# A change to a kernel

A Trainium2 kernel in raw Bass. Each change is traced through the code before it is run; then its result is given, and at the end why.

## The inputs

From the reference program:

~~~python
kernel_name = 'mk_conv_attn_hybrid_d2_conv_nhwc256_r4_ce2d47'
~~~

The reference program's inputs, by name, type and shape:

~~~text
x: float32 [32, 56, 56, 64]
L0_conv_qkv_w: float32 [192, 64]
L0_conv_qkv_b: float32 [192]
L0_conv_conv3_w: float32 [64, 1, 3, 3]
L0_conv_conv5_w: float32 [64, 1, 5, 5]
L0_conv_conv7_w: float32 [64, 1, 7, 7]
L0_conv_ffn_in_w: float32 [64, 64]
L0_conv_ffn_out_w: float32 [64, 64]
L0_conv_ln_g: float32 [64]
L0_conv_ln_b: float32 [64]
L1_attn_W_ih: float32 [64, 64]
L1_attn_W_hh: float32 [64, 64]
L1_attn_b_ih: float32 [64]
L1_attn_b_hh: float32 [64]
L1_ffn_Wr: float32 [64, 8]
L1_ffn_br: float32 [8]
L1_ffn_ln_g: float32 [8, 64]
L1_ffn_ln_b: float32 [8, 64]
L1_ffn_W1: float32 [8, 64, 256]
L1_ffn_b1: float32 [8, 256]
L1_ffn_W2: float32 [8, 256, 64]
L1_ffn_b2: float32 [8, 64]
~~~

## The kernel

This version passes the check below. Parts that the changes do not touch are left out, as marked.

~~~python
from contextlib import ExitStack
import concourse.bass as bass
from concourse import mybir
F32 = mybir.dt.float32
F32R = mybir.dt.float32r
BF16 = mybir.dt.bfloat16
ALU = mybir.AluOpType
ACT = mybir.ActivationFunctionType
AX = mybir.AxisListType
IMAGES, SIDE, CH = 32, 56, 64
WS = 7
TOK = WS * WS
HEADS, HD = 4, 16
EXPERTS, HID = 8, 256
LN_EPS = 1e-5
PAD = 64
GROUP = 2
CHUNKS = 4 * GROUP
CW = 8 * TOK
UNITS = 4 * CHUNKS
PAIRS = 2 * UNITS
ROWS2 = 2 * TOK
HW2 = CW * 2
HALVES = IMAGES * 2
BIG = 3.0e38
OFF = 2 * WS - 1
ITERS = IMAGES // GROUP
WLOADS = 32
# ... lines 29 to 35 stand in the diff
GROWS = PARTS * 2 * EXPERTS
WINDOW = 128 + 2 * GC - 2
CONSTS = 2 * 128 + WINDOW + 128 * GC + HEADS + EXPERTS
# ... lines 39 to 42 left out
    def upto(self, i, n):
        return i * (self.per * self.step) + (PRIME + n) * self.step
def constants():
# ... lines 46 to 51 left out
    for part in range(2):
        for j in range(2):
            c[64 * j:64 * j + 64, 256 + 2 * GC - 2 + 32 * part + j] = 1.0 / CH
            for k in range(GC):
                lo = 256 + WINDOW + 128 * k + 64 * j
# ... lines 57 to 71 left out
def program(nc, A, ctx):
# ... lines 73 to 75 left out
    def sem(name, per=1, step=1):
        s = Sem(ctx.enter_context(nc.semaphore(name)), per, step)
        all_sems.append(s)
        return s
    PS = ctx.enter_context(nc.psum_tensor("banks", [128, 8, 512], F32))
    def bank(b):
# ... lines 82 to 88 stand in the diff
    centre = const[:, 128:256]
    mean_rows = const[:, 256:256 + WINDOW]
    rows_back = const[:, 256 + WINDOW:256 + WINDOW + 128 * GC]
    headmask = const[:, CONSTS - 12:CONSTS - 8]
    rank = const[0:ROWS2, CONSTS - 8:CONSTS]
# ... lines 94 to 109 left out
    b_r = sa("b_r", [ROWS2, 2 * EXPERTS])
# ... lines 111 to 115 left out
    k_heads = sa("k_heads", [128, 2, 8, HEADS, TOK])
# ... lines 117 to 122 left out
    xo = sa("xo", [128, PAIRS, CH])
    xoT = sa("xoT", [128, CHUNKS * CW])
# ... lines 125 to 132 left out
    lg = sa("lg", [ROWS2, 2 * UNITS, EXPERTS])
    oh1 = sa("oh1", [ROWS2, 2 * UNITS, EXPERTS])
    gate3 = sa("gate3", [ROWS2, UNITS, PARTS, 2 * EXPERTS], BF16)
    ident_b = sa("ident_b", [128, 128], BF16)
    r_small = sa("r_small", [128, 8, 2 * UNITS])
    mx = sa("mx", [128, 2, 8])
    tT = [xT[:, c // 4, c % 4, :, 0:TOK] for c in range(CHUNKS)]
    z1 = xoT
    t2 = ffn_u
    dev = xoT
    th = xn
    lg_rows = sq[:, 0, :]
    var_rows = [t[0:2 * GC].rearrange("p a b -> p (a b)")[:, 0:CW] for t in (lg, oh1)]
# ... lines 146 to 154 stand in the diff
    raw3, raw5, raw7 = lg[0:CH, 0:2, :], lg[0:CH, 8:12, :], lg[0:CH, 16:23, :]
    raw3 = raw3.rearrange("p a b -> p (a b)")[:, 0:9]
# ... lines 157 to 162 left out
    w1 = sm("w1", [128, EXPERTS, HID])
# ... lines 164 to 172 left out
    gatel = sm("gatel", [GROWS, 2, HW2], BF16)
# ... lines 174 to 183 left out
    passed = sem("passed")
# ... lines 185 to 192 left out
    x_loaded = sem("x_loaded", 8 * GROUP, 16)
    rows_done = sem("rows_done", 1)
    xt_mm = sem("xt_mm", 8)
    xt_done = sem("xt_done", 8)
# ... lines 197 to 200 left out
    k_done = sem("k_done", CHUNKS)
    kh_done = sem("kh_done", CHUNKS)
    v_done = sem("v_done", CHUNKS)
    v_swapped = [sem(f"v_swapped{k}", CHUNKS, 16) for k in range(2)]
    vh_done = sem("vh_done", CHUNKS)
    s_mm = sem("s_mm", UNITS)
    max_done = sem("max_done", UNITS)
    sub_done = sem("sub_done", UNITS)
    exp_done = sem("exp_done", UNITS)
    pt_mm = sem("pt_mm", UNITS)
    pt_done = sem("pt_done", UNITS)
    o_mm = sem("o_mm", UNITS)
    rden_done = sem("rden_done", UNITS)
    o_done = sem("o_done", UNITS)
    conv_mm = sem("conv_mm", 8)
    conv_done = sem("conv_done", 8)
    xot_mm = sem("xot_mm", CHUNKS)
# ... lines 218 to 221 left out
    d_mm = [sem(f"d_mm{n}", CHUNKS) for n in range(3)]
    sq_done = [sem(f"sq_done{n}", CHUNKS) for n in range(3)]
    dev_done = [sem(f"dev_done{n}", CHUNKS) for n in range(3)]
# ... lines 225 to 230 left out
    mul_done = [sem(f"mul_done{n}", CHUNKS) for n in range(3)]
    h_mm = sem("h_mm", CHUNKS)
    h_done = sem("h_done", CHUNKS)
    t2_done = sem("t2_done", CHUNKS)
    vrow_done = sem("vrow_done", GRP)
    vt_mm = sem("vt_mm", 1)
    zsd_done = sem("zsd_done", 1)
    lgr_mm = sem("lgr_mm", 1)
# ... lines 239 to 245 stand in the diff
    gt_done = sem("gt_done", CHUNKS)
    t2_stored = sem("t2_stored", CHUNKS, 16)
    xn_stored = [sem(f"xn_stored{k}", CHUNKS // 2, 16) for k in range(2)]
    gate_stored = sem("gate_stored", 4, 16)
    E = EXPERTS
# ... lines 251 to 254 left out
    half_in = [sem(f"half_in{k}", 3, 16) for k in range(2)]
    hi_done = sem("hi_done", C2)
    xs_done = sem("xs_done", C2)
    wr_mm = sem("wr_mm", C2 * E)
    wr_done = sem("wr_done", C2 * E)
    a_mm = sem("a_mm", C2 * E * 2)
    g_done = sem("g_done", C2 * E * 2)
    y_mm = sem("y_mm", C2 * E)
    yw_done = sem("yw_done", C2 * E)
    acc_done = sem("acc_done", C2 * E)
    ot_mm = sem("ot_mm", C2)
    ot_done = sem("ot_done", C2)
# ... lines 267 to 272 stand in the diff
    def end_of_phase1(eng):
        eng.drain().then_inc(phase1_end.h, 1)
        eng.wait_ge(phase1_end.h, PRIME + 5)
    @block.sync
    def _(sp):
        count = [0]
        def load(dst, src):
            sp.dma_start(dst, src).then_inc(wloaded.h, 16)
            count[0] += 1
        load(const[:], A["const"])
        sp.wait_ge(zeroed.h, PRIME + 2)
        for s in range(2):
            lo, hi = 64 * s, 64 * s + 64
# ... lines 286 to 302 left out
        for dst, name in ((raw3, "conv3f"), (raw5, "conv5f"), (raw7, "conv7f")):
            sp.dma_start(dst, A[name]).then_inc(taps_in.h, 16)
        def load_x(image0):
            for m in range(GROUP):
                for s in range(2):
                    for r in range(2):
                        for u in range(2):
                            sp.dma_start(x_in[TOK * r:TOK * r + TOK, m, s, u].rearrange("p w k -> p (w k)"),
                                         x_v[image0 + m, s, r, u]).then_inc(x_loaded.h, 16)
        load_x(0)
        sp.wait_ge(taps_step.h, PRIME + 6)
        sp.dma_start(taps_dram.rearrange("x c n -> c x n"), spread.rearrange("p x u v -> p x (u v)")
                     ).then_inc(taps_saved.h, 16)
        sp.wait_ge(taps_saved.h, PRIME + 16)
        sp.wait_ge(zeroed.h, PRIME + 2)
        for s in range(2):
            for y in range(WS):
# ... lines 320 to 329 stand in the diff
                sp.wait_ge(v_done.h, v_done.upto(i, c + 1))
                for j in range(2):
# ... lines 332 to 337 stand in the diff
                             t2[:, c * CW:c * CW + CW]).then_inc(t2_stored.h, 16)
            for c in range(CHUNKS):
# ... lines 340 to 355 stand in the diff
            sp.dma_start(dst, src).then_inc(m_wloaded.h, 16)
            count[0] += 1
        for s in range(2):
            lo, hi = 64 * s, 64 * s + 64
            mload(w1[lo:hi], A["W1"].rearrange("e k h -> k e h"))
            mload(b2[lo:hi], A["b2T"])
            mload(ge[lo:hi], A["ln_geT"])
            mload(be[lo:hi], A["ln_beT"])
# ... lines 364 to 366 left out
        mload(sel[:], A["sel"])
        assert count[0] == MLOADS
# ... lines 369 to 375 stand in the diff
        def m_iteration(i, following):
            for c in range(C2):
                sp.wait_ge(ot_done.h, ot_done.upto(i, c + 1))
                for s in range(2):
                    sp.dma_start(out_v[i, c, s], ot[TOK * s:TOK * s + TOK, c % 2, :]).then_inc(out_stored[c % 2].h, 16)
                if following and c % 2 == 1:
                    sp.wait_ge(wr_mm.h, wr_mm.upto(i, (c + 1) * E))
                    sp.sem_inc(passed.h, 1)
                    sp.wait_ge(xs_done.h, xs_done.upto(i, c + 2))
# ... lines 385 to 388 left out
        for k in range(2):
            sp.wait_ge(out_stored[k].h, out_stored[k].upto(IMAGES, 0))
    @block.gpsimd
    def _(pool):
        for s in all_sems:
            pool.sem_inc(s.h, PRIME * s.step)
# ... lines 395 to 397 left out
        nc.gpsimd.memset(xT[:], 0.0)
        nc.gpsimd.memset(rs_parts[:].bitcast(F32), 0.0)
# ... lines 400 to 405 stand in the diff
            part = v_heads[64 * k:64 * k + 64].rearrange("p a w h s i d -> p (a w h s) i d")
            last = nc.gpsimd.memset(part[:, :, k, HD:HD + 1], 20.0)
        last.then_inc(zeroed.h, 1)
        pool.wait_ge(zeroed.h, PRIME + 3)
        def settle():
            pool.sem_inc(passed.h, 1)
        def copy(out, src):
            return nc.gpsimd.tensor_scalar(out, src, 1.0, 1.0, ALU.mult, ALU.mult)
        def heads_of_k(i, c):
            if c:
                pool.wait_ge(vh_done.h, vh_done.upto(i, c))
# ... lines 417 to 423 stand in the diff
                last = nc.gpsimd.tensor_scalar(k_heads[:, c % 2, :, h, :], k_sb[:, 0], headmask[:, h:h + 1], 1.0,
                                               ALU.mult, ALU.mult)
            last.then_inc(kh_done.h, 1)
        def heads_of_v(i, c):
            pool.wait_ge(kh_done.h, kh_done.upto(i, c + 1))
            pool.wait_ge(v_done.h, v_done.upto(i, c + 1))
            pool.wait_ge(o_mm.h, o_mm.upto(i, 4 * (c - 1)))
            if c == 0:
                pool.wait_ge(conv_mm.h, conv_mm.upto(i, 0))
            settle()
            for j in range(2):
                p = slice(64 * j, 64 * j + 64)
                for s in range(2):
                    copy(v_heads[p, c % 2, :, :, s, j, 0:HD],
                         v_tok[p, c % 2, :, s, :].rearrange("p q (h d) -> p q h d", h=HEADS))
# ... lines 439 to 462 stand in the diff
            pool.wait_ge(acc_done.h, acc_done.upto(i, max(0, (c - 1) * E + 3)))
            if c % 2 == 0:
                pool.wait_ge(half_in[k].h, half_in[k].upto(i + (c == C2), 3))
            pool.wait_ge(a_mm.h, a_mm.upto(i, 2 * E * (c - 1)))
# ... lines 467 to 478 left out
        def m_iteration(i, following):
            for c in range(C2):
                for e in range(E):
# ... lines 482 to 491 left out
                    nc.gpsimd.tensor_tensor(acc[:, c % 2, :], yw[:, n % 4, :], other, ALU.add
                                            ).then_inc(acc_done.h, 1)
                    if e == 2 and (c + 1 < C2 or following):
# ... lines 495 to 497 left out
            m_iteration(i, True)
        m_iteration(IMAGES - 1, False)
# ... lines 500 to 511 stand in the diff
            last.then_inc(xt_done.h, 1)
        def evacuate_qk(i, c):
# ... lines 514 to 516 left out
            for s in range(2):
                p = slice(64 * s, 64 * s + 64)
                last = nc.scalar.activation(q_diag[p, c % 2, :, s, 0:TOK], src[p], ACT.Identity,
                                            bias=bq[p], scale=HD ** -0.5)
# ... lines 521 to 523 left out
            nc.scalar.activation(k_sb[:, 0].rearrange("p w t -> p (w t)"), bank(1)[:, 0:CW], ACT.Identity,
                                 bias=bk).then_inc(k_done.h, 1)
        def exponential(i, u):
            act.wait_ge(sub_done.h, sub_done.upto(i, u + 1))
            v = probs[:, u % 3].rearrange("p h j k -> p (h j) k")[:, :, 0:TOK]
            nc.scalar.activation(v, v, ACT.Exp).then_inc(exp_done.h, 1)
        def evacuate_pt(i, u):
            act.wait_ge(pt_mm.h, pt_mm.upto(i, u + 1))
            act.wait_ge(o_mm.h, o_mm.upto(i, u - 1))
            nc.scalar.activation(probsT[:, u % 2, :], bank(4 + u % 2), ACT.Copy).then_inc(pt_done.h, 1)
        def deviations(i, n, c):
            bias = lnb_c if n == 1 else 0.0
            act.wait_ge(d_mm[n].h, d_mm[n].upto(i, c + 1))
# ... lines 537 to 540 left out
            if n == 0 and c == 0:
                act.wait_ge(lgt_mm.h, lgt_mm.upto(i, 0))
            d = bank(c % 2)[:, 0:CW]
            nc.scalar.activation(sq[:, c % 2, :], d, ACT.Square, bias=bias).then_inc(sq_done[n].h, 1)
            nc.scalar.activation(dev[:, c * CW:c * CW + CW], d, ACT.Identity if n == 1 else ACT.Copy, bias=bias
                                 ).then_inc(dev_done[n].h, 1)
        def root(i, n, grp):
            act.wait_ge(var_mm[n].h, var_mm[n].upto(i, GC * grp + GC))
            act.wait_ge(rs_done[(n - 1) % 3].h, rs_done[(n - 1) % 3].upto(i, (grp + 1) if n else grp + 1 - GRP))
            v = bank(2 + grp)[:, 0:CW]
            if n < 2:
                nc.scalar.activation(sd[:, grp, :], v, ACT.Sqrt, bias=eps_c).then_inc(sd_done[n].h, 1)
# ... lines 553 to 563 stand in the diff
                    evacuate_qk(i, u // 4 + 1)
                if u < UNITS:
# ... lines 566 to 574 stand in the diff
            for k in range(CHUNKS + 2):
                if k < CHUNKS:
# ... lines 577 to 580 left out
                        act.wait_ge(xn_stored[k].h, xn_stored[k].upto(i, 0))
                    nc.scalar.activation(th[:, k % 2, :], bank(4 + k % 2)[:, 0:CW], ACT.Tanh, scale=0.5
# ... lines 583 to 593 stand in the diff
                    c = k - 1
                    act.wait_ge(h_mm.h, h_mm.upto(i, c + 1))
                    act.wait_ge(t2_done.h, t2_done.upto(i, c - 3))
                    nc.scalar.activation(hid[:, (c % 4) * CW:(c % 4) * CW + CW], bank(4 + c % 2)[:, 0:CW], ACT.Tanh,
# ... lines 598 to 600 left out
                if k == CHUNKS:
                    root(i, 2, 0)
            root(i, 2, 1)
# ... lines 604 to 621 stand in the diff
            for c in range(C2):
                for e in range(E):
                    for m in range(2):
                        n = (c * E + e) * 2 + m
                        act.wait_ge(a_mm.h, a_mm.upto(i, n + 1))
                        act.wait_ge(y_mm.h, y_mm.upto(i, c * E + e - 1))
# ... lines 628 to 632 left out
    def _(dve):
        steps = [0]
        def step(ins):
            steps[0] += 1
            ins.then_inc(prepared.h, 1)
# ... lines 638 to 641 left out
        for n, (raw, size) in enumerate(((raw7, 7), (raw5, 5), (raw3, 3))):
            lo = (OFF - size) // 2
            dve.wait_ge(taps_step.h, PRIME + n + 1)
            part = grid[:, lo:lo + size, lo:lo + size]
            nc.vector.scalar_tensor_tensor(part, raw.rearrange("p (a b) -> p a b", b=size), 0.25 * 0.2, part,
                                           ALU.mult, ALU.add).then_inc(taps_step.h, 1)
        dve.wait_ge(taps_step.h, PRIME + 4)
        mid = grid[:, WS - 1:WS, WS - 1:WS]
        nc.vector.tensor_scalar(mid, mid, 1.0, None, ALU.add).then_inc(taps_step.h, 1)
# ... lines 651 to 684 left out
        def normalise(i, u):
            dve.wait_ge(o_mm.h, o_mm.upto(i, u + 1))
            o = bank(6 + u % 2)[:, 0:4 * 68].rearrange("p (h s j d) -> p h s j d", h=HEADS, s=2, j=2)
            if u == 0:
                dve.wait_ge(xt_mm.h, xt_mm.upto(i, 8))
# ... lines 690 to 700 left out
        def inverse_deviation(i, n, grp):
            dve.wait_ge(sd_done[n].h, sd_done[n].upto(i, grp + 1))
            nc.vector.reciprocal(rs[:, grp, :], sd[:, grp, :]).then_inc(rs_done[n].h, 1)
            dve.wait_ge(rs_done[n].h, rs_done[n].upto(i, grp + 1))
            if n:
                dve.wait_ge(bc_mm[n - 1].h, bc_mm[n - 1].upto(i, GC * grp + GC))
            else:
                dve.wait_ge(bc_mm[2].h, bc_mm[2].upto(i, GC * (grp + 1 - GRP)))
# ... lines 709 to 713 left out
        def scale(i, n, c):
            cols = slice(c * CW, c * CW + CW)
            dve.wait_ge(bc_mm[n].h, bc_mm[n].upto(i, c + 1))
            dve.wait_ge(dev_done[n].h, dev_done[n].upto(i, c + 1))
            r = bank(6 + c % 2)[:, 0:CW]
            if n == 0:
                nc.vector.scalar_tensor_tensor(tT[c], by_window(dev[:, cols]), lng, by_window(r), ALU.mult, ALU.mult
                                               ).then_inc(mul_done[0].h, 1)
            elif n == 1:
                nc.vector.tensor_tensor(z1[:, cols], dev[:, cols], r, ALU.mult).then_inc(mul_done[1].h, 1)
            else:
                dve.wait_ge(xn_stored[c % 2].h, xn_stored[c % 2].upto(i, c // 2))
                nc.vector.tensor_tensor(xn[:, c % 2, :], dev[:, cols], r, ALU.mult).then_inc(mul_done[2].h, 1)
        def residual(i, c):
            cols = slice(c * CW, c * CW + CW)
            dve.wait_ge(h_done.h, h_done.upto(i, c + 1))
            dve.wait_ge(d_mm[0].h, d_mm[0].upto(i, CHUNKS))
# ... lines 731 to 784 stand in the diff
                    normalise(i, u - 3)
            dve.wait_ge(o_done.h, o_done.upto(i, UNITS))
            for n in range(8):
                dve.wait_ge(conv_mm.h, conv_mm.upto(i, n + 1))
                part = xo[:, :, 8 * n:8 * n + 8].rearrange("p n k -> p k n")
                nc.vector.tensor_tensor(part, bank(n % 2).rearrange("p (k n) -> p k n", n=PAIRS), part, ALU.add
                                        ).then_inc(conv_done.h, 1)
            for c in range(CHUNKS):
# ... lines 793 to 795 left out
                nc.vector.scalar_tensor_tensor(ffn_u[:, c * CW:c * CW + CW], th[:, c % 2, :], 1.0,
                                               bank(4 + c % 2)[:, 0:CW], ALU.add, ALU.mult).then_inc(u_done.h, 1)
# ... lines 798 to 803 left out
            for k in range(CHUNKS + 2):
                if k < CHUNKS:
                    scale(i, 1, k)
# ... lines 807 to 810 left out
            inverse_deviation(i, 2, 0)
            for c in range(CHUNKS):
# ... lines 813 to 819 stand in the diff
            m_steps[0] += 1
            ins.then_inc(m_step.h, 1)
            dve.wait_ge(m_step.h, PRIME + m_steps[0])
        dve.wait_ge(m_bias_mm.h, PRIME + 1)
        mstep(nc.vector.tensor_tensor(b1[:].rearrange("p e m -> p (e m)"), bank(7)[:, 0:2 * E],
                                      b1[:].rearrange("p e m -> p (e m)"), ALU.add))
        mstep(nc.vector.tensor_tensor(w1[:], w1[:], ge[:].unsqueeze(2).broadcast_to([128, E, HID]), ALU.mult))
# ... lines 827 to 834 left out
        def weigh(i, n):
# ... lines 836 to 839 left out
            nc.vector.scalar_tensor_tensor(yw[:, n % 4, :], bank(4 + n % 2)[:, 0:CW], b2[:, e:e + 1],
                                           wrep[:, n % 4, :], ALU.add, ALU.mult).then_inc(yw_done.h, 1)
        def evacuate_out(i, c):
            dve.wait_ge(ot_mm.h, ot_mm.upto(i, c + 1))
            dve.wait_ge(out_stored[c % 2].h, out_stored[c % 2].upto(i, 2 * (c // 2)))
            nc.vector.tensor_copy(ot[:, c % 2, :], bank(6)[0:ROWS2, :]).then_inc(ot_done.h, 1)
# ... lines 846 to 858 left out
    def _(pe):
# ... lines 860 to 866 left out
        def project_qk(i, c):
            x = xT[:, c // 4, c % 4, :, 0:TOK]
            if c == 0:
                pe.wait_ge(xt_done.h, xt_done.upto(i, 8))
            else:
                pe.wait_ge(v_done.h, v_done.upto(i, c))
            mm(by_window(bank(0)[:, 0:CW]), wq[:], x, start=True, stop=True).then_inc(q_mm.h, 1)
            if c > 0:
                pe.wait_ge(k_done.h, k_done.upto(i, c))
# ... lines 876 to 883 left out
        def scores(i, u):
# ... lines 885 to 890 left out
            for j in range(2):
                w = 2 * q + j
                out = bank(2 + u % 2)[:, 0:CW].rearrange("p (h j k) -> p h j k", h=HEADS, j=2)
                last = mm(out[:, :, j, :], q_diag[:, c % 2, w].rearrange("p a b -> p (a b)"),
# ... lines 895 to 900 stand in the diff
            for h in range(HEADS):
                last = nc.tensor.transpose(bank(4 + u % 2)[:, 128 * h:128 * h + 128],
                                           probs[:, u % 3, h].rearrange("p a b -> p (a b)"), ident)
            last.then_inc(pt_mm.h, 1)
        def attend(i, u):
            c, q = u // 4, u % 4
            if q == 0:
                pe.wait_ge(vh_done.h, vh_done.upto(i, c + 1))
# ... lines 909 to 914 stand in the diff
            last.then_inc(o_mm.h, 1)
        def ffn(i, c):
# ... lines 917 to 919 left out
            else:
                pe.wait_ge(pt_done.h, pt_done.upto(i, UNITS))
            mm(bank(4 + c % 2)[:, 0:CW], w_in[:], xoT[:, c * CW:c * CW + CW], start=True, stop=True
               ).then_inc(f_mm.h, 1)
        def centred(i, n, c):
            cols = slice(c * CW, c * CW + CW)
            out = bank(c % 2)[:, 0:CW]
            if c >= 2:
                pe.wait_ge(sq_done[n].h, sq_done[n].upto(i, c - 1))
                pe.wait_ge(dev_done[n].h, dev_done[n].upto(i, c - 1))
            elif n == 0:
                pe.wait_ge(xot_done.h, xot_done.upto(i, CHUNKS))
            else:
                pe.wait_ge(sq_done[n - 1].h, sq_done[n - 1].upto(i, CHUNKS))
                pe.wait_ge(dev_done[n - 1].h, dev_done[n - 1].upto(i, CHUNKS))
            if n == 0:
                pe.wait_ge(u_done.h, u_done.upto(i, c + 1))
                mm(out, w_outc[:], ffn_u[:, cols], start=True, stop=False)
                mm(out, centre, xoT[:, cols], start=False, stop=True).then_inc(d_mm[0].h, 1)
            elif n == 1:
                pe.wait_ge(mul_done[0].h, mul_done[0].upto(i, c + 1))
                mm(by_window(out), centre, tT[c], start=True, stop=True).then_inc(d_mm[1].h, 1)
            else:
                pe.wait_ge(t2_done.h, t2_done.upto(i, c + 1))
                mm(out, centre, t2[:, cols], start=True, stop=True).then_inc(d_mm[2].h, 1)
        def variance(i, n, c):
            grp, k = c // GC, c % GC
            pe.wait_ge(sq_done[n].h, sq_done[n].upto(i, c + 1))
            if k == 0 and n == 0:
                pe.wait_ge(sub_done.h, sub_done.upto(i, UNITS))
            elif k == 0:
                pe.wait_ge(sd_done[n - 1].h, sd_done[n - 1].upto(i, grp + 1))
            lo = 2 * GC - 2 - 2 * k
            mm(bank(2 + grp)[:, 0:CW], mean_rows[:, lo:lo + 128], sq[:, c % 2, :], start=(k == 0), stop=(k == GC - 1)
               ).then_inc(var_mm[n].h, 1)
        def spread_rows(i, n, c):
            grp = c // GC
            pe.wait_ge(parts_done[n].h, parts_done[n].upto(i, grp + 1))
            if c >= 2:
# ... lines 959 to 964 stand in the diff
               ).then_inc(bc_mm[n].h, 1)
        def recur(i, c):
            pe.wait_ge(mul_done[1].h, mul_done[1].upto(i, c + 1))
# ... lines 968 to 973 left out
        def logits(i):
            pe.wait_ge(h_done.h, h_done.upto(i, CHUNKS))
            for c in range(CHUNKS):
                lo = 112 - 16 * c
                last = mm(bank(4)[:, 0:CW], wr_rows[:, lo:lo + 128], t2[:, c * CW:c * CW + CW],
# ... lines 979 to 992 stand in the diff
        def turn_logits(i):
            pe.wait_ge(lgr_done.h, lgr_done.upto(i, 1))
            for q in range(4):
# ... lines 996 to 1018 stand in the diff
                if u < UNITS:
                    scores(i, u)
                if u % 4 == 0 and u // 4 + 1 < CHUNKS:
                    project_qk(i, u // 4 + 1)
                if u % 4 == 2 and u // 4 + 1 < CHUNKS:
                    project_v(i, u // 4 + 1)
                if 2 <= u < UNITS + 2:
# ... lines 1026 to 1031 stand in the diff
            pe.wait_ge(vh_done.h, vh_done.upto(i, CHUNKS))
            for k in range(2):
                pe.wait_ge(v_swapped[k].h, v_swapped[k].upto(i, CHUNKS))
            for n in range(8):
                if n >= 2:
                    pe.wait_ge(conv_done.h, conv_done.upto(i, n - 1))
# ... lines 1038 to 1043 left out
            for c in range(CHUNKS):
# ... lines 1045 to 1050 left out
                last.then_inc(xot_mm.h, 1)
# ... lines 1052 to 1071 left out
                    centred(i, 2, k - 3)
                if k >= 4:
                    variance(i, 2, k - 4)
# ... lines 1075 to 1095 stand in the diff
            for m in range(2):
                last = mm(bank(7)[:, 2 * e + m:2 * e + m + 1], w1[0:CH, e, 128 * m:128 * m + 128], be[0:CH, e:e + 1],
                          start=True, stop=True)
        last.then_inc(m_bias_mm.h, 1)
        pe.wait_ge(m_step.h, PRIME + M_STEPS)
        def spread_gate(i, n):
            c, e = n // E, n % E
            if n % (2 * E) == 0:
                pe.wait_ge(half_in[c // 2].h, half_in[c // 2].upto(i, 3))
# ... lines 1105 to 1127 left out
        def turn_out(i, c):
            pe.wait_ge(acc_done.h, acc_done.upto(i, (c + 1) * E))
# ... lines 1130 to 1191 left out
~~~

## The check

Each version is built for the chip and then run in the instruction-level simulator with its race detector on. The run must end, and the outputs must be finite and agree with the reference within bounds. A version can fail by a data race, a semaphore race, a deadlock, NaN or inf, wrong values, a read of memory that it has not written, or a refusal by the build. The simulator fills memory that was never written with NaN and refuses most reads of bytes that still belong to an earlier tile.

## Change 1, to the kernel above

~~~diff
--- before.py
+++ after.py
@@ -29,7 +29,8 @@
 MLOADS = 12
 PREP_STEPS = 11
 M_STEPS = 5
-ROUTER_STEPS = 22
+ROUTER_STEPS = 21
+TH_STEP = 12
 GC = 4
 GRP = CHUNKS // GC
 PARTS = 3
@@ -82,7 +83,7 @@
         return PS[:, b, :]
     t2_dram = nc.dram_tensor("t2_scratch", (HALVES, 128, HW2), F32, kind="Internal").ap()
     xn_dram = nc.dram_tensor("xn_scratch", (HALVES, 128, HW2), F32, kind="Internal").ap()
-    gate_dram = nc.dram_tensor("gate_scratch", (HALVES, GROWS, HW2), BF16, kind="Internal").ap()
+    gate_dram = nc.dram_tensor("gate_scratch", (HALVES + CHUNKS // 2, GROWS, HW2), BF16, kind="Internal").ap()
     taps_dram = nc.dram_tensor("taps_scratch", (WS, CH, OFF * WS), F32, kind="Internal").ap()
     const = sb("const", [128, CONSTS])
     ident = const[:, 0:128]
@@ -146,9 +147,8 @@
     gate_rest = oh1
     gate = lg
     x_rows = xo[0:ROWS2].rearrange("p (m u w s) k -> p m u w s k", m=GROUP, u=2, w=8)
-    gateT = k_heads[0:GROWS].rearrange("p a w h t -> p (a w h t)")[:, 0:CHUNKS * CW // 2].bitcast(BF16)
-    oh2 = xo[0:ROWS2, 0:2 * UNITS * EXPERTS // CH, :].rearrange("p a b -> p (a b)").rearrange(
-        "p (g e) -> p g e", e=EXPERTS)
+    gateT = xoT[0:GROWS, 0:CHUNKS * CW // 2].bitcast(BF16)
+    oh2 = xoT[0:ROWS2, CHUNKS * CW // 2:CHUNKS * CW // 2 + 2 * UNITS * EXPERTS].rearrange("p (g e) -> p g e", e=EXPERTS)
     taps = xo[0:CH, 0:3, :].rearrange("p a b -> p (a b)")[:, 0:OFF * OFF]
     spread = xo[0:CH, 3:13, :].rearrange("p a b -> p (a b)")[:, 0:WS * OFF * WS].rearrange(
         "p (x u v) -> p x u v", x=WS, u=OFF)
@@ -239,7 +239,7 @@
     lgr_done = sem("lgr_done", 1)
     lgt_mm = sem("lgt_mm", 1)
     r_step = sem("r_step", ROUTER_STEPS)
-    dl_done = sem("dl_done", 1)
+    z_step = sem("z_step", 3)
     gth_done = sem("gth_done", 1)
     gate_done = sem("gate_done", 1)
     gt_mm = sem("gt_mm", CHUNKS)
@@ -267,6 +267,13 @@
     out_stored = [sem(f"out_stored{k}", C2, 16) for k in range(2)]
     x_v = A["x"].rearrange("b (a s r u) (c w) k -> b s r u a c (w k)", a=WS, s=2, r=2, u=2, c=WS, w=8)
     out_v = A["out"].rearrange("b (a s r) (c w) k -> b r s a c (w k)", a=WS, s=2, r=4, c=WS, w=8)
+    def unit_of_step(n):
+        return n + 2 if n < TH_STEP else n + 3
+    TH_UNIT = unit_of_step(TH_STEP - 1) + 1
+    GATE_UNITS = range(unit_of_step(ROUTER_STEPS) + 2, unit_of_step(ROUTER_STEPS) + 6)
+    assert GATE_UNITS[-1] < UNITS
+    def gate_bank(c):
+        return bank(6 + c % 2)[0:GROWS, 280:280 + CW // 2].bitcast(BF16)
     def by_window(ap):
         return ap.rearrange("p (w t) -> p w t", t=TOK)
     block = ctx.enter_context(nc.Block())
@@ -320,10 +327,13 @@
                 p = 64 * s + WS * y
                 sp.dma_start(conv_m[p:p + WS, :, s, 0:TOK],
                              taps_dram[:, :, WS * (WS - 1 - y):WS * (WS - 1 - y) + TOK]).then_inc(conv_w.h, 16)
+        def store_gates(i):
+            for q in range(4):
+                sp.wait_ge(gt_done.h, gt_done.upto(i, 2 * q + 2))
+                sp.dma_start(gate_dram[i * 4 + q], gateT[:, q * HW2:q * HW2 + HW2]).then_inc(gate_stored.h, 16)
         def iteration(i, following):
-            if following:
-                sp.wait_ge(rows_done.h, rows_done.upto(i, 1))
-                load_x((i + 1) * GROUP)
+            sp.wait_ge(rows_done.h, rows_done.upto(i, 1))
+            load_x((i + 1 if following else i) * GROUP)
             sp.wait_ge(conv_mm.h, conv_mm.upto(i, 0))
             sp.sem_inc(passed.h, 1)
             for c in range(CHUNKS):
@@ -332,6 +342,7 @@
                     to, fro = slice(64 - 64 * j, 128 - 64 * j), slice(64 * j, 64 * j + 64)
                     sp.dma_start(v_all[to, 8 * c:8 * c + 8, :].rearrange("p (q j) k -> p q j k", j=2)[:, :, j, :],
                                  v_tok[fro, c % 2, :, 1 - j, :]).then_inc(v_swapped[c % 2].h, 16)
+            store_gates(i)
             for c in range(CHUNKS):
                 sp.wait_ge(t2_done.h, t2_done.upto(i, c + 1))
                 sp.dma_start(t2_dram[i * 4 + c // 2, :, (c % 2) * CW:(c % 2) * CW + CW],
@@ -340,16 +351,14 @@
                 sp.wait_ge(mul_done[2].h, mul_done[2].upto(i, c + 1))
                 sp.dma_start(xn_dram[i * 4 + c // 2, :, (c % 2) * CW:(c % 2) * CW + CW],
                              xn[:, c % 2, :]).then_inc(xn_stored[c % 2].h, 16)
-            for q in range(4):
-                sp.wait_ge(gt_done.h, gt_done.upto(i, 2 * q + 2))
-                sp.dma_start(gate_dram[i * 4 + q], gateT[:, q * HW2:q * HW2 + HW2]).then_inc(gate_stored.h, 16)
         with sp.Fori(0, ITERS - 1) as i:
             iteration(i, True)
         iteration(ITERS - 1, False)
+        store_gates(ITERS)
         sp.wait_ge(t2_stored.h, t2_stored.upto(ITERS, 0))
         for k in range(2):
             sp.wait_ge(xn_stored[k].h, xn_stored[k].upto(ITERS, 0))
-        sp.wait_ge(gate_stored.h, gate_stored.upto(ITERS, 0))
+        sp.wait_ge(gate_stored.h, gate_stored.upto(ITERS, 4))
         end_of_phase1(sp)
         count[0] = 0
         def mload(dst, src):
@@ -369,7 +378,7 @@
         def load_half(image, k):
             half = image * 2 + k
             sp.dma_start(xnl[:, k, :], xn_dram[half]).then_inc(half_in[k].h, 16)
-            sp.dma_start(gatel[:, k, :], gate_dram[half]).then_inc(half_in[k].h, 16)
+            sp.dma_start(gatel[:, k, :], gate_dram[image * 2 + (k + CHUNKS // 2)]).then_inc(half_in[k].h, 16)
             sp.dma_start(t2l[:, k, :], t2_dram[half]).then_inc(half_in[k].h, 16)
         for k in range(2):
             load_half(0, k)
@@ -400,6 +409,7 @@
         nc.gpsimd.memset(q_diag[:], 0.0)
         nc.gpsimd.memset(probs[:], 0.0)
         nc.gpsimd.memset(hid[:], 0.0)
+        nc.gpsimd.memset(lg[:], 0.0)
         nc.gpsimd.memset(v_heads[:], 0.0).then_inc(zeroed.h, 1)
         pool.wait_ge(zeroed.h, PRIME + 2)
         for k in range(2):
@@ -417,7 +427,6 @@
             else:
                 pool.wait_ge(rows_done.h, rows_done.upto(i, 1))
             pool.wait_ge(k_done.h, k_done.upto(i, c + 1))
-            pool.wait_ge(gate_stored.h, gate_stored.upto(i, 0))
             pool.wait_ge(s_mm.h, s_mm.upto(i, 4 * (c - 1)))
             settle()
             for h in range(HEADS):
@@ -439,24 +448,22 @@
                 own = v_all[p, 8 * c:8 * c + 8, :].rearrange("p (q j) k -> p q j k", j=2)[:, :, j, :]
                 last = copy(own, v_tok[p, c % 2, :, j, :])
             last.then_inc(vh_done.h, 1)
-        def regroup_x(i):
-            pool.wait_ge(vh_done.h, vh_done.upto(i, 0))
-            pool.wait_ge(x_loaded.h, x_loaded.upto(i, 8 * GROUP))
-            pool.wait_ge(xot_mm.h, xot_mm.upto(i, 0))
-            pool.wait_ge(gate_done.h, gate_done.upto(i, 0))
+        def regroup_x(i, ahead):
+            pool.wait_ge(vh_done.h, vh_done.upto(i, CHUNKS * ahead))
+            pool.wait_ge(x_loaded.h, x_loaded.upto(i, 8 * GROUP * (1 + ahead)))
+            pool.wait_ge(xot_mm.h, xot_mm.upto(i, CHUNKS * ahead))
             settle()
             for m in range(GROUP):
                 for s in range(2):
                     last = copy(x_rows[:, m, :, :, s, :], x_in[:, m, s])
             last.then_inc(rows_done.h, 1)
         pool.wait_ge(taps_saved.h, PRIME + 16)
+        regroup_x(0, 0)
         with pool.Fori(0, ITERS) as i:
-            regroup_x(i)
-            heads_of_k(i, 0)
-            heads_of_v(i, 0)
-            for c in range(1, CHUNKS):
+            for c in range(CHUNKS):
                 heads_of_k(i, c)
                 heads_of_v(i, c)
+            regroup_x(i, 1)
         end_of_phase1(pool)
         def split_x(i, c):
             k = (c % C2) // 2
@@ -500,12 +507,12 @@
     @block.scalar
     def _(act):
         act.wait_ge(prepared.h, PRIME + PREP_STEPS)
-        def evacuate_xT(i, n):
+        def evacuate_xT(i, ahead, n):
             m, u, wh = n // 4, (n // 2) % 2, n % 2
-            act.wait_ge(xt_mm.h, xt_mm.upto(i, n + 1))
+            act.wait_ge(xt_mm.h, xt_mm.upto(i, 8 * ahead + n + 1))
             if n == 0:
-                act.wait_ge(t2_done.h, t2_done.upto(i, 0))
-                act.wait_ge(d_mm[1].h, d_mm[1].upto(i, 0))
+                act.wait_ge(t2_done.h, t2_done.upto(i, CHUNKS * ahead))
+                act.wait_ge(d_mm[1].h, d_mm[1].upto(i, CHUNKS * ahead))
             src = bank(n % 2)[:, 0:CW].rearrange("p (w r t) -> p r w t", r=2, t=TOK)
             for r in range(2):
                 last = nc.scalar.activation(xT[:, m, 2 * r + u, 4 * wh:4 * wh + 4, 0:TOK], src[:, r], ACT.Copy)
@@ -553,11 +560,19 @@
                 return
             nc.scalar.activation(sd[:, grp, :], v, ACT.Sqrt, bias=eps2_c, scale=1.0 + LN_EPS
                                  ).then_inc(sd_done[n].h, 1)
-            act.wait_ge(gate_done.h, gate_done.upto(i, 0))
+            act.wait_ge(gate_done.h, gate_done.upto(i, 1))
             nc.scalar.activation(var_rows[grp], v[0:2 * GC], ACT.Copy).then_inc(vrow_done.h, 1)
+        def second_gate(i):
+            act.wait_ge(r_step.h, r_step.upto(i, TH_STEP))
+            nc.scalar.activation(r_small[0:ROWS2, 5, :], r_small[0:ROWS2, 4, :], ACT.Exp, scale=-1.0
+                                 ).then_inc(gth_done.h, 1)
+        def evacuate_gates(i, c):
+            act.wait_ge(gt_mm.h, gt_mm.upto(i, c + 1))
+            act.wait_ge(mul_done[2].h, mul_done[2].upto(i, 0))
+            nc.scalar.activation(gateT[:, c * CW:c * CW + CW], gate_bank(c), ACT.Copy).then_inc(gt_done.h, 1)
+        for n in range(8):
+            evacuate_xT(0, 0, n)
         with act.Fori(0, ITERS) as i:
-            for n in range(8):
-                evacuate_xT(i, n)
             evacuate_qk(i, 0)
             for u in range(UNITS + 2):
                 if u % 4 == 0 and u // 4 + 1 < CHUNKS:
@@ -566,9 +581,15 @@
                     exponential(i, u)
                 if u >= 2:
                     evacuate_pt(i, u - 2)
+                if u == TH_UNIT:
+                    second_gate(i)
+                if u in GATE_UNITS:
+                    for c in range(2):
+                        evacuate_gates(i, 2 * (u - GATE_UNITS[0]) + c)
             for c in range(CHUNKS):
                 act.wait_ge(xot_mm.h, xot_mm.upto(i, c + 1))
-                act.wait_ge(mul_done[2].h, mul_done[2].upto(i, 0))
+                act.wait_ge(gate_stored.h, gate_stored.upto(i, 4))
+                act.wait_ge(gate_done.h, gate_done.upto(i, 1))
                 nc.scalar.activation(xoT[:, c * CW:c * CW + CW].rearrange("p (a t) -> p a t", t=TOK),
                                      bank(c % 2).rearrange("p (a t) -> p a t", t=PAD)[:, :, 0:TOK],
                                      ACT.Copy).then_inc(xot_done.h, 1)
@@ -583,11 +604,13 @@
                                          ).then_inc(th_done.h, 1)
                 if k >= 2:
                     deviations(i, 0, k - 2)
-            root(i, 0, 0)
+                if k == CHUNKS:
+                    root(i, 0, 0)
             root(i, 0, 1)
             for c in range(CHUNKS):
                 deviations(i, 1, c)
-            root(i, 1, 0)
+                if c == CHUNKS - 3:
+                    root(i, 1, 0)
             root(i, 1, 1)
             for k in range(CHUNKS + 3):
                 if 1 <= k <= CHUNKS:
@@ -604,18 +627,15 @@
             act.wait_ge(lgr_mm.h, lgr_mm.upto(i, 1))
             act.wait_ge(var_mm[2].h, var_mm[2].upto(i, CHUNKS))
             nc.scalar.activation(lg_rows, bank(4)[:, 0:CW], ACT.Copy).then_inc(lgr_done.h, 1)
+            for n in range(8):
+                evacuate_xT(i, 1, n)
             act.wait_ge(vt_mm.h, vt_mm.upto(i, 1))
-            act.wait_ge(gate_done.h, gate_done.upto(i, 0))
-            nc.scalar.activation(r_small[0:ROWS2, 7, :], bank(0)[0:ROWS2, 0:2 * UNITS], ACT.Sqrt,
+            act.wait_ge(gate_done.h, gate_done.upto(i, 1))
+            nc.scalar.activation(r_small[0:ROWS2, 7, :], bank(4)[0:ROWS2, 0:2 * UNITS], ACT.Sqrt,
                                  bias=eps_c[0:ROWS2]).then_inc(zsd_done.h, 1)
-            act.wait_ge(dl_done.h, dl_done.upto(i, 1))
-            nc.scalar.activation(r_small[0:ROWS2, 5, :], r_small[0:ROWS2, 4, :], ACT.Tanh, scale=0.5
-                                 ).then_inc(gth_done.h, 1)
-            for c in range(CHUNKS):
-                act.wait_ge(gt_mm.h, gt_mm.upto(i, c + 1))
-                act.wait_ge(gate_stored.h, gate_stored.upto(i, 0))
-                nc.scalar.activation(gateT[:, c * CW:c * CW + CW], bank(6 + c % 2)[0:GROWS, :].bitcast(BF16)[:, 0:CW],
-                                     ACT.Copy).then_inc(gt_done.h, 1)
+        second_gate(ITERS)
+        for c in range(CHUNKS):
+            evacuate_gates(ITERS, c)
         end_of_phase1(act)
         act.wait_ge(m_step.h, PRIME + M_STEPS)
         def m_iteration(i):
@@ -731,54 +751,82 @@
             dve.wait_ge(mul_done[0].h, mul_done[0].upto(i, CHUNKS))
             nc.vector.scalar_tensor_tensor(by_window(t2[:, cols]), tT[c], lnb,
                                            by_window(hid[:, (c % 4) * CW:(c % 4) * CW + CW]), ALU.add, ALU.add).then_inc(t2_done.h, 1)
-        def route(i):
-            n = [0]
+        def scale_logits(i):
             wide = [ROWS2, 2 * UNITS, E]
-            def rstep(ins):
-                n[0] += 1
-                ins.then_inc(r_step.h, 1)
-                dve.wait_ge(r_step.h, r_step.upto(i, n[0]))
+            dve.wait_ge(zsd_done.h, zsd_done.upto(i, 1))
+            nc.vector.reciprocal(r_small[0:ROWS2, 6, :], r_small[0:ROWS2, 7, :]).then_inc(z_step.h, 1)
+            dve.wait_ge(z_step.h, z_step.upto(i, 1))
+            dve.wait_ge(lgt_mm.h, lgt_mm.upto(i, 1))
+            nc.vector.tensor_tensor(lg[:], bank(5)[0:ROWS2].rearrange("p (n e) -> p n e", e=E),
+                                    r_small[0:ROWS2, 6, :].unsqueeze(2).broadcast_to(wide), ALU.mult
+                                    ).then_inc(z_step.h, 1)
+            dve.wait_ge(z_step.h, z_step.upto(i, 2))
+            by_pair = lg[:].rearrange("p (n j) e -> p n (j e)", j=2)
+            nc.vector.tensor_tensor(by_pair, by_pair, b_r[:].unsqueeze(1).broadcast_to([ROWS2, UNITS, 2 * E]), ALU.add
+                                    ).then_inc(z_step.h, 1)
+        def route(i, n):
+            wide = [ROWS2, 2 * UNITS, E]
+            def row(x):
+                return r_small[0:ROWS2, x, :]
             def over(x):
-                return r_small[0:ROWS2, x, :].unsqueeze(2).broadcast_to(wide)
-            rk = rank.unsqueeze(1).broadcast_to(wide)
-            dve.wait_ge(zsd_done.h, zsd_done.upto(i, 1))
-            rstep(nc.vector.reciprocal(r_small[0:ROWS2, 6, :], r_small[0:ROWS2, 7, :]))
-            dve.wait_ge(lgt_mm.h, lgt_mm.upto(i, 1))
-            rstep(nc.vector.tensor_tensor(lg[:], bank(5)[0:ROWS2].rearrange("p (n e) -> p n e", e=E), over(6), ALU.mult))
-            by_pair = lg[:].rearrange("p (n j) e -> p n (j e)", j=2)
-            rstep(nc.vector.tensor_tensor(by_pair, by_pair, b_r[:].unsqueeze(1).broadcast_to([ROWS2, UNITS, 2 * E]),
-                                          ALU.add))
-            dve.wait_ge(gt_mm.h, gt_mm.upto(i, 0))
-            for k, oh in ((0, oh1), (1, oh2)):
-                best, first = r_small[0:ROWS2, 2 * k, :], r_small[0:ROWS2, 2 * k + 1, :]
-                rstep(nc.vector.tensor_reduce(best, lg[:], AX.X, ALU.max))
-                rstep(nc.vector.tensor_tensor(oh[:], lg[:], over(2 * k), ALU.is_equal))
-                rstep(nc.vector.tensor_tensor(oh[:], oh[:], rk, ALU.mult))
-                rstep(nc.vector.tensor_reduce(first, oh[:], AX.X, ALU.max))
-                rstep(nc.vector.tensor_tensor(oh[:], oh[:], over(2 * k + 1), ALU.is_equal))
-                if k == 0:
-                    rstep(nc.vector.scalar_tensor_tensor(lg[:], oh[:], -BIG, lg[:], ALU.mult, ALU.add))
-            nc.vector.tensor_tensor(r_small[0:ROWS2, 4, :], r_small[0:ROWS2, 0, :], r_small[0:ROWS2, 2, :],
-                                    ALU.subtract).then_inc(dl_done.h, 1)
-            dve.wait_ge(gth_done.h, gth_done.upto(i, 1))
-            rstep(nc.vector.tensor_scalar(r_small[0:ROWS2, 6, :], r_small[0:ROWS2, 5, :], 0.5, 0.5, ALU.mult, ALU.add))
-            rstep(nc.vector.tensor_scalar(r_small[0:ROWS2, 7, :], r_small[0:ROWS2, 5, :], -0.5, 0.5, ALU.mult, ALU.add))
-            rstep(nc.vector.tensor_tensor(oh1[:], oh1[:], over(6), ALU.mult))
-            rstep(nc.vector.tensor_tensor(oh2[:], oh2[:], over(7), ALU.mult))
-            rstep(nc.vector.tensor_tensor(gate[:], oh1[:], oh2[:], ALU.add))
+                return row(x).unsqueeze(2).broadcast_to(wide)
+            if n:
+                dve.wait_ge(r_step.h, r_step.upto(i, n))
+            else:
+                dve.wait_ge(z_step.h, z_step.upto(i, 0))
+            oh = oh1 if n < 6 else oh2
+            best, first = (0, 1) if n < 6 else (2, 3)
             part = [gate3[:, :, k, :] for k in range(PARTS)]
             whole = gate[:].rearrange("p (u j) e -> p u (j e)", j=2)
             rest = gate_rest[:].rearrange("p (u j) e -> p u (j e)", j=2)
-            rstep(nc.vector.tensor_copy(part[0], whole))
-            rstep(nc.vector.tensor_tensor(rest, whole, part[0], ALU.subtract))
-            rstep(nc.vector.tensor_copy(part[1], rest))
-            assert n[0] == ROUTER_STEPS
-            nc.vector.tensor_tensor(part[2], rest, part[1], ALU.subtract).then_inc(gate_done.h, 1)
+            v = nc.vector
+            if n in (0, 6):
+                ins = v.tensor_reduce(row(best), lg[:], AX.X, ALU.max)
+            elif n in (1, 7):
+                if n == 7:
+                    dve.wait_ge(mul_done[2].h, mul_done[2].upto(i, 0))
+                ins = v.tensor_tensor(oh[:], lg[:], over(best), ALU.is_equal)
+            elif n in (2, 8):
+                ins = v.tensor_tensor(oh[:], oh[:], rank.unsqueeze(1).broadcast_to(wide), ALU.mult)
+            elif n in (3, 9):
+                ins = v.tensor_reduce(row(first), oh[:], AX.X, ALU.max)
+            elif n in (4, 10):
+                ins = v.tensor_tensor(oh[:], oh[:], over(first), ALU.is_equal)
+            elif n == 5:
+                ins = v.scalar_tensor_tensor(lg[:], oh[:], -BIG, lg[:], ALU.mult, ALU.add)
+            elif n == 11:
+                ins = v.tensor_tensor(row(4), row(0), row(2), ALU.subtract)
+            elif n == 12:
+                dve.wait_ge(gth_done.h, gth_done.upto(i, 1))
+                ins = v.tensor_scalar(row(6), row(5), 1.0, None, ALU.add)
+            elif n == 13:
+                ins = v.reciprocal(row(6), row(6))
+            elif n == 14:
+                ins = v.tensor_tensor(row(7), row(5), row(6), ALU.mult)
+            elif n == 15:
+                ins = v.tensor_tensor(oh1[:], oh1[:], over(6), ALU.mult)
+            elif n == 16:
+                ins = v.tensor_tensor(oh2[:], oh2[:], over(7), ALU.mult)
+            elif n == 17:
+                ins = v.tensor_tensor(gate[:], oh1[:], oh2[:], ALU.add)
+            elif n == 18:
+                dve.wait_ge(gt_mm.h, gt_mm.upto(i, 0))
+                ins = v.tensor_copy(part[0], whole)
+            elif n == 19:
+                ins = v.tensor_tensor(rest, whole, part[0], ALU.subtract)
+            elif n == 20:
+                ins = v.tensor_copy(part[1], rest)
+            else:
+                ins = v.tensor_tensor(part[2], rest, part[1], ALU.subtract)
+            ins.then_inc(r_step.h if n < ROUTER_STEPS else gate_done.h, 1)
         with dve.Fori(0, ITERS) as i:
             evacuate_v(i, 0)
             for u in range(UNITS + 3):
                 if u < UNITS:
                     less_max(i, u)
+                for n in range(ROUTER_STEPS + 1):
+                    if unit_of_step(n) == u:
+                        route(i, n)
                 if u % 4 == 2 and u // 4 + 1 < CHUNKS:
                     evacuate_v(i, u // 4 + 1)
                 if u >= 3:
@@ -813,7 +861,9 @@
                 scale(i, 2, c)
                 if c == 0:
                     inverse_deviation(i, 2, 1)
-            route(i)
+            scale_logits(i)
+        for n in range(ROUTER_STEPS + 1):
+            route(ITERS, n)
         end_of_phase1(dve)
         m_steps = [0]
         def mstep(ins):
@@ -895,6 +945,8 @@
                           k_heads[:, c % 2, w], start=True, stop=True)
             last.then_inc(s_mm.h, 1)
         def turn_probs(i, u):
+            if u == 0:
+                pe.wait_ge(z_step.h, z_step.upto(i, 0))
             pe.wait_ge(exp_done.h, exp_done.upto(i, u + 1))
             if u >= 2:
                 pe.wait_ge(pt_done.h, pt_done.upto(i, u - 1))
@@ -909,6 +961,8 @@
             pe.wait_ge(pt_done.h, pt_done.upto(i, u + 1))
             if u >= 2:
                 pe.wait_ge(o_done.h, o_done.upto(i, u - 1))
+            else:
+                pe.wait_ge(mul_done[2].h, mul_done[2].upto(i, 0))
             for h in range(HEADS):
                 last = mm(bank(6 + u % 2)[:, 68 * h:68 * h + 68], probsT[:, u % 2, 128 * h:128 * h + 128],
                           v_heads[:, c % 2, q, h].rearrange("p s j d -> p (s j d)"), start=True, stop=True)
@@ -959,6 +1013,7 @@
                 pe.wait_ge(mul_done[n].h, mul_done[n].upto(i, c - 1))
             elif n == 0:
                 pe.wait_ge(o_done.h, o_done.upto(i, UNITS))
+                pe.wait_ge(gt_done.h, gt_done.upto(i, CHUNKS))
             else:
                 pe.wait_ge(mul_done[n - 1].h, mul_done[n - 1].upto(i, CHUNKS))
             mm(bank(6 + c % 2)[:, 0:CW], from_rows[:, c % GC, :], rs_parts[:, grp, :], start=True, stop=True
@@ -979,14 +1034,13 @@
                           start=(c == 0), stop=(c == CHUNKS - 1))
             last.then_inc(lgr_mm.h, 1)
         def turn_variances(i):
-            pe.wait_ge(sq_done[2].h, sq_done[2].upto(i, CHUNKS))
-            pe.wait_ge(dev_done[2].h, dev_done[2].upto(i, CHUNKS))
+            pe.wait_ge(lgr_done.h, lgr_done.upto(i, 1))
             pe.wait_ge(vrow_done.h, vrow_done.upto(i, GRP))
             pe.sem_inc(passed.h, 1)
             for q in range(4):
                 for grp in range(GRP):
                     lo = (GRP * q + grp) * 2 * GC
-                    last = nc.tensor.transpose(bank(0)[0:ROWS2, lo:lo + 2 * GC],
+                    last = nc.tensor.transpose(bank(4)[0:ROWS2, lo:lo + 2 * GC],
                                                var_rows[grp][:, ROWS2 * q:ROWS2 * q + ROWS2],
                                                ident[0:2 * GC, 0:2 * GC])
             last.then_inc(vt_mm.h, 1)
@@ -996,23 +1050,37 @@
                 last = nc.tensor.transpose(bank(5)[0:ROWS2, 128 * q:128 * q + 128],
                                            lg_rows[:, ROWS2 * q:ROWS2 * q + ROWS2], ident)
             last.then_inc(lgt_mm.h, 1)
+        def turn_x(i, ahead, n):
+            m, u, wh = n // 4, (n // 2) % 2, n % 2
+            if n == 0:
+                pe.wait_ge(rows_done.h, rows_done.upto(i, 1 + ahead))
+                if ahead:
+                    pe.wait_ge(sq_done[2].h, sq_done[2].upto(i, CHUNKS))
+                    pe.wait_ge(dev_done[2].h, dev_done[2].upto(i, CHUNKS))
+            if n >= 2:
+                pe.wait_ge(xt_done.h, xt_done.upto(i, 8 * ahead + n - 1))
+            for w in range(4):
+                last = nc.tensor.transpose(bank(n % 2)[:, ROWS2 * w:ROWS2 * w + ROWS2],
+                                           x_rows[:, m, u, 4 * wh + w].rearrange("p s k -> p (s k)"),
+                                           ident[0:ROWS2, 0:ROWS2])
+            last.then_inc(xt_mm.h, 1)
+        def turn_gates(i, c):
+            if c >= 2:
+                pe.wait_ge(gt_done.h, gt_done.upto(i, c - 1))
+            else:
+                pe.wait_ge(gate_done.h, gate_done.upto(i, 1))
+                pe.wait_ge(mul_done[2].h, mul_done[2].upto(i, 0))
+            pe.sem_inc(passed.h, 1)
+            for q in range(4):
+                last = nc.tensor.transpose(gate_bank(c)[:, ROWS2 * q:ROWS2 * q + ROWS2],
+                                           gate3[:, CHUNKS * q + c].rearrange("p k n -> p (k n)"),
+                                           ident_b[0:ROWS2, 0:ROWS2])
+            last.then_inc(gt_mm.h, 1)
+        for n in range(8):
+            turn_x(0, 0, n)
         with pe.Fori(0, ITERS) as i:
-            pe.wait_ge(zsd_done.h, zsd_done.upto(i, 0))
-            pe.wait_ge(dev_done[2].h, dev_done[2].upto(i, 0))
             pe.wait_ge(sd_done[2].h, sd_done[2].upto(i, 0))
             pe.wait_ge(vrow_done.h, vrow_done.upto(i, 0))
-            pe.wait_ge(lgr_done.h, lgr_done.upto(i, 0))
-            pe.wait_ge(gate_done.h, gate_done.upto(i, 0))
-            pe.wait_ge(gt_done.h, gt_done.upto(i, 0))
-            pe.wait_ge(rows_done.h, rows_done.upto(i, 1))
-            for n in range(8):
-                m, u, wh = n // 4, (n // 2) % 2, n % 2
-                if n >= 2:
-                    pe.wait_ge(xt_done.h, xt_done.upto(i, n - 1))
-                for w in range(4):
-                    last = nc.tensor.transpose(bank(n % 2)[:, ROWS2 * w:ROWS2 * w + ROWS2],
-                                               x_rows[:, m, u, 4 * wh + w].rearrange("p s k -> p (s k)"), ident[0:ROWS2, 0:ROWS2])
-                last.then_inc(xt_mm.h, 1)
             project_qk(i, 0)
             project_v(i, 0)
             for u in range(UNITS + 3):
@@ -1026,6 +1094,9 @@
                     turn_probs(i, u - 2)
                 if u >= 3:
                     attend(i, u - 3)
+                if u in GATE_UNITS:
+                    for c in range(2):
+                        turn_gates(i, 2 * (u - GATE_UNITS[0]) + c)
             pe.wait_ge(conv_w.h, PRIME + 16 * 2 * WS)
             pe.wait_ge(v_done.h, v_done.upto(i, CHUNKS))
             pe.wait_ge(k_done.h, k_done.upto(i, CHUNKS))
@@ -1075,21 +1146,14 @@
             logits(i)
             for c in range(CHUNKS):
                 spread_rows(i, 2, c)
+                if c in (1, 3):
+                    for n in range(4):
+                        turn_x(i, 1, 2 * (c - 1) + n)
                 if c == GC - 1:
+                    turn_logits(i)
                     turn_variances(i)
-                    turn_logits(i)
-            pe.wait_ge(gate_done.h, gate_done.upto(i, 1))
-            for c in range(CHUNKS):
-                if c >= 2:
-                    pe.wait_ge(gt_done.h, gt_done.upto(i, c - 1))
-                else:
-                    pe.wait_ge(mul_done[2].h, mul_done[2].upto(i, CHUNKS))
-                pe.sem_inc(passed.h, 1)
-                for q in range(4):
-                    last = nc.tensor.transpose(
-                        bank(6 + c % 2)[0:GROWS, :].bitcast(BF16)[:, ROWS2 * q:ROWS2 * q + ROWS2],
-                        gate3[:, CHUNKS * q + c].rearrange("p k n -> p (k n)"), ident_b[0:ROWS2, 0:ROWS2])
-                last.then_inc(gt_mm.h, 1)
+        for c in range(CHUNKS):
+            turn_gates(ITERS, c)
         end_of_phase1(pe)
         pe.wait_ge(m_wloaded.h, PRIME + 16 * MLOADS)
         for e in range(E):
~~~

### Trace

1. Hunks in order.
- ROUTER_STEPS 22→21, TH_STEP 12; `gate_dram` grows to 68 halves.
- `gateT` and `oh2` move into `xoT`; `dl_done` becomes `z_step` (3 per trip).
- New `unit_of_step`, `TH_UNIT`, `GATE_UNITS`, `gate_bank` (banks 6/7, columns from 280).
- SP: `store_gates` moves into the attention part, with one more call after the loop; `load_x` runs every trip; `gatel` reads 4 halves on.
- Pool: memset of `lg`; `gate_stored` and `gate_done` waits dropped; `regroup_x` runs one trip ahead.
- - ACT: `evacuate_xT` ahead; `second_gate` (Exp) and `evacuate_gates` go into the unit loop; `root(i,0,0)` and `root(i,1,0)` come earlier; the Sqrt reads bank 4.
- DVE: `scale_logits` at trip end; `route` spread over the next trip's units.
- PE: new waits in `turn_probs`, `attend`, `spread_rows`; `turn_variances` writes bank 4; new `turn_x`, `turn_gates`; six trip-head waits removed.

2. Constants. CHUNKS=8, UNITS=32, CW=392, ROWS2=98, GROWS=48, ITERS=16. Steps n=0..11 fall on u=2..13, n=12..21 on u=15..24. TH_UNIT=14. GATE_UNITS=range(26,30), and 29<32. `r_step` gets 21 increments per trip, `gate_done` one. `gate_bank` covers fp32 columns 280..476, inside 512. `gateT` is `xoT` columns 0..1568 and `oh2` is 1568..2080, inside 3136. `gate_dram` index reaches 16*4+3=67 and the read 63+4=67, both below 68.

3. First reads in trip 0. `route(0,0)` reads `lg`, which the new memset covers ahead of the memset carrying `zeroed`. Route 0 follows `less_max(0,2)`, which needs scores, `kh_done` and so Pool past `zeroed`. `oh1`, `oh2` and `r_small` rows 0..7 are each written before they are read: rows 0,1 at n=0,3, rows 2,3 at n=6,9, row 4 at 11, row 5 by ACT, rows 6,7 at 12..14. With lg=0: best 0, second best 0, exp(0)=1, gates 0.5. All finite, and halves 0..3 are never read back. The gate formula 1/(1+e^-d) equals 0.5+0.5·tanh(d/2).

4. Banks 6/7 shared by `turn_gates` and `attend`. PE at u=26 issues `attend(i,23)` into `bank(7)[:, 0:272]`, then `turn_gates(i,0)` into bank 6 columns 280.. and `turn_gates(i,1)` into bank 7 columns 280... DVE `normalise(i,23)` waits `o_mm.upto(i,24)` and reads `bank(7)[:, 0:272]`, on all partitions. Is the PE write of `turn_gates(i,1)` ordered with that read? Its waits are `gate_done.upto(i,1)` and `mul_done[2].upto(i,0)`. `gate_done` comes from route n=21 at DVE u=24; `normalise(i,23)` is at DVE u=26, later. Nothing waits for `o_done` 24. The transposes follow `attend(23)` directly while DVE starts reading the same bank, partitions 0..47 overlapping.

5. The same for ACT. `evacuate_gates(i,1)` reads bank 7 after `gt_mm` 2; `normalise(23)` reads bank 7 on DVE, and `attend(i,25)` writes it after `pt_done` 26 and `o_done` 24 only. ACT order is `evacuate_pt(24)`, gates 0,1 at u=26, then `evacuate_pt(25)` at u=27. `attend(24)` into bank 6 needs only `pt_done` 25, signalled just before `evacuate_gates(0)` reads bank 6. So a PE write of bank 6 columns 0..272 is unordered with an ACT read of columns 280..476. The Trainium skill, "PSUM — Partial Sum Buffer", states that two engines on one bank and quadrant collide even at disjoint columns, reads against reads included, and that PSUM is to be guarded by bank, not address. The bytes are disjoint but the bank accesses are unordered on every trip. In the passing code the gate transposes waited `mul_done[2].upto(i, CHUNKS)` and the trip head waited `gt_done`, so banks 6/7 had one user at a time.

6. Banks 0/1 for `turn_x` ahead. n=0 waits `sq_done[2]` and `dev_done[2]` at CHUNKS, the last readers. `project_qk(i+1,0)` waits `xt_done.upto(i+1,8)`: the prologue gives 8, trip i adds 8, so the count is 8(i+1)+8 after trip i and matches. `xt_mm.upto(i, 8+n+1)` is consistent.

7. Deadlock at trip end? PE: `logits`, spread 0,1, turn_x 0..3, spread 2,3, turn_x 4..7, `turn_logits`, `turn_variances`, spread 4..7. ACT: roots, `lg_rows` copy, `evacuate_xT` 0..7, Sqrt after `vt_mm`. `turn_x` n≥2 needs `xt_done` n-1, which ACT gives after `lgr_done`, needing only `lgr_mm` and `var_mm[2]`. `evacuate_xT` overwrites `xT` (`tT`) after `t2_done` and `d_mm[1]` at CHUNKS. `root(i,2,.)` waits `gate_done.upto(i,1)`, set at u=24. `rows_done.upto(i,2)` comes from `regroup_x(i,1)` after `xot_mm` CHUNKS and the next load. The load waits `rows_done.upto(i,1)`, which orders the `x_in` overwrite. No cycle here.

8. Deadlock in the unit loop? `second_gate` at ACT u=14 needs DVE route 11 at u=13, which lies behind `less_max(13)` and `normalise(9)`; these need `pt_done` 10 and earlier, already issued. DVE n=12 at u=15 needs `gth_done`, behind `exponential(14)`, which needs `less_max(14)`, earlier. PE gates at u=26 need DVE u=24, behind `normalise(20)`. `turn_gates` c=2 needs `gt_done` 1 at ACT u=26, behind `evacuate_pt(24)` from PE u=26. SP stores gates after the v swaps and before the t2 stores; the `xoT` copy waits `gate_stored.upto(i,4)`, reachable. Each wait points backward.

9. Earlier roots. In the first loop `root(i,0,0)` at k=8 needs `var_mm[0]` 4, from `deviations` 0..3 (k≤5). `root(i,1,0)` after c=5 needs `var_mm[1]` 4; PE's interleave of `centred` and `variance` is in omitted lines.

10. Bank 4 and `lg`. `turn_variances` waits `lgr_done`, the copy out of bank 4. The next `turn_probs(0)` waits `z_step.upto(i,0)`, all three steps of the previous trip, so it follows the Sqrt read of bank 4 and the DVE read of bank 5. `scale_logits` overwrites `lg` (`var_rows[0]`) after `zsd_done`, which follows `vt_mm`. `route` n=1 writes `oh1` after the same chain.

11. `xoT` aliases. `oh2` is written at n=7 after `mul_done[2].upto(i,0)`; `gateT` likewise. The `xoT` copy waits `gate_stored` and `gate_done`. `gate3` rewrite at n=18 waits `gt_mm.upto(i,0)`. `regroup_x(i,1)` writes `xo` after `xot_mm` CHUNKS; `normalise(i+1,0)` waits `xt_mm.upto(i+1,8)`. These close. Banks 2/3 keep the `sd_done[2]` and `vrow_done` head waits.

12. Weighing. Counts, SBUF aliases and first reads close, and no cycle appears. The open item is banks 6/7 at u=26..29 of trip 0: the `turn_gates` write against the `normalise` read, and the `attend` write against the `evacuate_gates` read, with no semaphore between them. The columns were chosen disjoint, so a purely byte-wise detector would let it through, but the bank rule makes it a conflict on every schedule. The forecast is a PSUM bank conflict in the first trip.

Verdict before the run: it fails with a data race (chance of passing: 30 in 100).

### Result

The version failed with a data race.

~~~text
PsumBankConflict: PSUM bank conflict (core 0): PE WRITE(banks) and the earlier DVE READ(banks) both use PSUM bank 6, partitions 0-31, and nothing orders them: the earlier instruction is DVE instruction #195 and engine PE is only synchronized with DVE instructions through #192.
Prior Instruction I-2921 : DVE TensorTensor wait:S[rden_done]>=R[DVE_tmp_2851] out=[dt.float32@xo_set+2816:[[4096, 64], [16, 4], [64, 2], [1, 16]]] in=[dt.float32@banks_set+3072:[[4096, 64], [68, 4], [17, 2], [1, 16]], dt.float32@rden_set:[[16, 64], [1, 8], [0, 16]]] op=AluOpType.mult 
Current Instruction I-4494 :  PE Matmult out=[dt.bfloat16@banks_set+6704:[[8192, 48], [1, 98]]] in=[dt.bfloat16@ident_b_set:[[128, 98], [1, 98]], dt.bfloat16@gate3_set:[[1536, 98], [1, 48]]] start_tensor_calc=True stop_tensor_calc=True is_transpose=True tile_size=(128, 64) tile_position=(0, 0) 
~~~

## Trying a fix

Steps 4 and 5 found this. xo offset 2816 makes DVE #195 `normalise(0,22)`; banks offset 6704 makes I-4494 `turn_gates(0,0)`, both bank 6. PE reached only DVE #192. Gate transposes need `o_done` first, and the following `attend` needs `gt_done`.

~~~diff
--- before.py
+++ after.py
@@ -1093,7 +1093,10 @@
                 if 2 <= u < UNITS + 2:
                     turn_probs(i, u - 2)
+                if u - 1 in GATE_UNITS:
+                    pe.wait_ge(gt_done.h, gt_done.upto(i, 2 * (u - GATE_UNITS[0])))
                 if u >= 3:
                     attend(i, u - 3)
                 if u in GATE_UNITS:
+                    pe.wait_ge(o_done.h, o_done.upto(i, u - 2))
                     for c in range(2):
                         turn_gates(i, 2 * (u - GATE_UNITS[0]) + c)
~~~

At PE u=26..29 all `attend` results issued so far are read before the gates are written; at u=27..30 the gates are evacuated before the next `attend`. DVE and ACT reads are thereby ordered through PE. Neither wait looks ahead: `o_done` u-2 comes in DVE unit u, `gt_done` 2(u-26) in ACT unit u-1. The remaining risk is a second fault behind this one, likely in omitted lines around the moved roots or the transposes ahead. Chance of passing: 77 in 100.

The patched version passed the check.

The run confirms that the two waits order banks 6 and 7 among PE, DVE and ACT; the patched version was not run on a chip. This cures the fault. It gives up the overlap of gate transposes with `normalise(i, u - 3)` and of evacuations with the next `attend`. `o_done` `u - 3` would do for the `turn_gates` call whose bank the last `attend` did not write: the first of the pair at u=26 and 28, the second at u=27 and 29. Naming unit 22 and trip 0 leaned on left-out lines.

## Why change 1 failed

The rule comes from the Trainium skill, "PSUM — Partial Sum Buffer": two engines on one bank and quadrant need ordering, even at disjoint columns. In the original kernel the transposes waited `mul_done[2].upto(i, CHUNKS)`, behind all normalising, and the trip head waited `gt_done`.

A chip would be harmed whenever the accesses overlap in time (not run): the skill page reports `PSUM_COLLISION`, status 1004, and wrong read data.

The trace in hindsight. Steps 4 and 5 decided it. Step 4 followed bank 7 (`turn_gates(i,1)` against `normalise(i,23)`); the reported pair is one earlier, in bank 6.

Step 5 is false in "`attend(24)` into bank 6 needs only `pt_done` 25": it also waits `o_done` 23 and, as q=0, `vh_done` 7. Neither orders it with `evacuate_gates(0)`, so that pair stands (no run reported it). Step 5 also lists `attend(i,25)` beside `evacuate_gates(i,1)` in bank 7, but that pair is ordered: PE passes `turn_gates(i,3)` at u=27, which waits `gt_done` 2, before it issues `attend(i,25)` at u=28. What that `attend` lacks is order with `evacuate_gates(i,3)`; in the patched version `gt_done` 4 supplies it.

Step 12's doubt about a byte-wise detector is settled: the message names a bank and a partition range although the columns are disjoint. Steps 3 and 9 rested on left-out lines, and so did step 4's account of what `normalise` reads.

Step 3's "With lg=0" is false for part of `lg`. SP waits `zeroed` at `PRIME + 2`, after the new memset, and then loads the convolution taps into `raw3`, `raw5` and `raw7`, which are views of `lg` on partitions 0..63; no printed line clears them before `route(0,0)`. Gates of 0.5 therefore do not follow there. This does no harm to the outputs, since halves 0..3 are never read back.

To carry over. When a change moves PE output into spare columns of a PSUM bank that a pipelined loop is already using, list every PE, ACT and DVE access to that bank and quadrant in the neighbouring units and find what orders each one with the new write and its evacuation: a wait between two engines, or program order between two TensorE instructions (which is not enough for writes from different row tiles of one tiling mode). Disjoint columns give no protection.
